# A change to a kernel

A Trainium2 kernel in Tile for eight cores. Each change is traced through the code before it is run; then its result is given, and at the end why.

## The inputs

From the reference program:

~~~python
kernel_name = 'mk_decoder_postln_d1_seqx_r4_3d5645'
~~~

The reference program's inputs, by name, type and shape, before any split over the cores:

~~~text
x: bfloat16 [8, 512, 256]
ctx_768: bfloat16 [8, 512, 192]
L0_attn_Wq: bfloat16 [256, 512]
L0_attn_Wk: bfloat16 [256, 512]
L0_attn_Wv: bfloat16 [256, 512]
L0_attn_Wo: bfloat16 [512, 256]
L0_attn_bo: bfloat16 [256]
L0_xattn_Wq: bfloat16 [256, 256]
L0_xattn_Wk: bfloat16 [192, 256]
L0_xattn_Wv: bfloat16 [192, 256]
L0_xattn_Wo: bfloat16 [256, 256]
L0_xattn_bo: bfloat16 [256]
L0_ffn_U1: bfloat16 [256, 64]
L0_ffn_V1: bfloat16 [64, 1024]
L0_ffn_b1: bfloat16 [1024]
L0_ffn_U2: bfloat16 [1024, 64]
L0_ffn_V2: bfloat16 [64, 256]
L0_ffn_b2: bfloat16 [256]
~~~

## The kernel

This version passes the check below.

~~~python
import concourse.bass as bass
import concourse.tile as tile
from concourse import mybir
from concourse.libnrt import PhysicalAddress, get_dma_mask_from_physical, logical_to_physical_core_id
from concourse.masks import make_identity
BF = mybir.dt.bfloat16
F32 = mybir.dt.float32
ACT = mybir.ActivationFunctionType
ALU = mybir.AluOpType
AX = mybir.AxisListType
ENG = mybir.EngineType
BODY = (ENG.PE, ENG.Activation, ENG.DVE, ENG.Pool, ENG.SP)
def input_shard_spec():
    b = ("core_a", "core_b", "hbm")
    return {"x": (b, None, None), "ctx_768": (b, None, None)}
def kernel(tc, ins, outs):
    nc = tc.nc
    out = outs[0]
    mm = nc.tensor.matmul
    with (
        tc.tile_pool(name="w", bufs=1) as wp,
        tc.tile_pool(name="s", bufs=2) as sp,
        tc.tile_pool(name="ps", bufs=1, space=bass.MemoryType.PSUM) as ps,
    ):
        def W(shape, name, dt=BF):
            return wp.tile(shape, dt, name=name)
        def S(shape, name, dt=BF, bufs=2):
            return sp.tile(shape, dt, name=name, bufs=bufs)
        five = ps.tile([128, 5, 512], F32, name="five")
        turn = [0]
        def big():
            turn[0] ^= 2
            return five[:, turn[0]:turn[0] + 2, :]
        def mid(shape, name, dt=F32):
            return ps.tile(shape, dt, name=name, tag="mid", bufs=3)
        ones = W([128, 128], "ones")
        nc.vector.memset(ones[:], 1.0)
        wide = ones[:].unsqueeze(1).to_broadcast([128, 4, 128])
        sel = W([128, 2], "sel")
        nc.vector.memset(sel[:], 0.0)
        nc.vector.memset(sel[0:64, 0:1], 1.0)
        nc.vector.memset(sel[64:128, 1:2], 1.0)
        zrow = W([1, 128], "zrow")
        nc.vector.memset(zrow[:], 0.0)
        ct = W([128, 4, 128], "ct")
        nc.vector.memset(ct[:], 0.0)
        pTs = [W([65, 128], f"pT{i}") for i in range(2)]
        qss = [W([65, 128], f"qs{i}") for i in range(4)]
        for b in pTs + qss:
            nc.vector.memset(b[64:65, :], 1.0)
        every = [W([128, 8, 256], f"every{t}") for t in range(4)]
        y3 = [W([128, 256], f"y3_{t}") for t in range(4)]
        xn = W([128, 4, 256], "xn")
        nc.sync.dma_start(out=xn[:], in_=ins["x"][0].rearrange("(t p) d -> p t d", p=128))
        def load(name, shape, rearr, eng, **kw):
            t = W(shape, name)
            eng.dma_start(out=t[:], in_=ins[name].rearrange(rearr, **kw))
            return t
        wk = load("L0_attn_Wk", [128, 2, 512], "(c p) h -> p c h", nc.sync, p=128)
        wv = load("L0_attn_Wv", [128, 2, 512], "(c p) h -> p c h", nc.sync, p=128)
        wq = load("L0_attn_Wq", [128, 2, 512], "(c p) h -> p c h", nc.sync, p=128)
        cn = W([128, 4, 192], "cn")
        nc.sync.dma_start(out=cn[:], in_=ins["ctx_768"][0].rearrange("(p t) d -> p t d", p=128))
        xwk = load("L0_xattn_Wk", [96, 2, 256], "(c p) h -> p c h", nc.sync, p=96)
        wo = load("L0_attn_Wo", [128, 4, 256], "(c p) h -> p c h", nc.sync, p=128)
        xwv = load("L0_xattn_Wv", [96, 2, 256], "(c p) h -> p c h", nc.sync, p=96)
        xwq = load("L0_xattn_Wq", [128, 2, 256], "(c p) h -> p c h", nc.sync, p=128)
        bo = W([128, 2, 256], "bo")
        nc.sync.dma_start(out=bo[:, 0, :], in_=ins["L0_attn_bo"][None, :].to_broadcast([128, 256]))
        nc.sync.dma_start(out=bo[:, 1, :], in_=ins["L0_xattn_bo"][None, :].to_broadcast([128, 256]))
        ident = W([128, 128], "ident")
        make_identity(nc, ident[:])
        ident = ident[:]
        mhalf = W([128, 1], "mhalf", F32)
        scr = W([128, 1], "scr", F32)
        nc.gpsimd.memset(mhalf[:], -0.5)
        nc.gpsimd.memset(scr[:], 1.0)
        nc.gpsimd.tensor_tensor(scr[:], scr[:], mhalf[:], ALU.pow)
        va = W([128, 4, 16, 17], "va")
        nc.gpsimd.memset(va[:], 1.0)
        u1 = W([128, 2, 128], "u1")
        nc.gpsimd.memset(u1[:], 0.0)
        u2 = W([128, 8, 128], "u2")
        nc.gpsimd.memset(u2[:], 0.0)
        xb = W([128, 4, 256], "xb", F32)
        nc.gpsimd.tensor_tensor(xb[:], xn[:], bo[:, 0:1, :].to_broadcast([128, 4, 256]), ALU.add)
        xwo = load("L0_xattn_Wo", [128, 2, 256], "(c p) h -> p c h", nc.gpsimd, p=128)
        nc.gpsimd.dma_start(out=u1[:, :, 0:64], in_=ins["L0_ffn_U1"].rearrange("(c p) h -> p c h", p=128))
        nc.gpsimd.dma_start(out=u2[:, :, 0:64], in_=ins["L0_ffn_U2"].rearrange("(c p) h -> p c h", p=128))
        v1 = W([65, 1024], "v1")
        nc.gpsimd.dma_start(out=v1[0:64, :], in_=ins["L0_ffn_V1"][:, :])
        nc.gpsimd.dma_start(out=v1[64:65, :], in_=ins["L0_ffn_b1"][None, :])
        v2 = W([65, 256], "v2")
        nc.gpsimd.dma_start(out=v2[0:64, :], in_=ins["L0_ffn_V2"][:, :])
        nc.gpsimd.dma_start(out=v2[64:65, :], in_=ins["L0_ffn_b2"][None, :])
        with tc.collective(replica_groups=[list(range(8))], shared_outs=[e[:] for e in every], sems=4) as cc:
            def send(t):
                for arm in tc.SwitchCoreId([ENG.Pool, ENG.SP], n=128):
                    rank = arm.logical % 8
                    root = logical_to_physical_core_id(arm.logical - rank)
                    pa = PhysicalAddress.from_phys(root)
                    mask = get_dma_mask_from_physical(arm.pa.phys, root)
                    cc.remote_dma(
                        every[t][:, rank, :], y3[t][:], remote_sem=cc.sems[t],
                        pid=pa.pnc, routing_id=pa.rid, dma_engine_mask=mask,
                    )
                    if rank == 0:
                        senders = [logical_to_physical_core_id(arm.logical + r) for r in range(8)]
                        total = sum(get_dma_mask_from_physical(p, root).bit_count() for p in senders)
                        cc.wait_inc(cc.sems[t], total, acquire=[every[t][:]])
                        nc.sync.dma_start(
                            out=out[:, t * 128:(t + 1) * 128, :].rearrange("r p d -> p r d"), in_=every[t][:]
                        )
            with tc.manual_schedule(engines={ENG.PE, ENG.Activation, ENG.DVE, ENG.Pool}):
                def idle(n):
                    for _ in range(n):
                        p = mid([128, 4, 128], "warm")
                        mm(p[:], ones[:], wide, start=True, stop=True)
                idle(6)
                masks = W([128, 8], "masks", F32)
                nc.vector.tensor_reduce(masks[:], ident.rearrange("p (h d) -> p h d", h=8), AX.X, ALU.add)
                maskb = W([128, 8], "maskb")
                nc.vector.tensor_copy(maskb[:], masks[:])
                xT = W([128, 2, 512], "xT")
                expk = W([128, 4, 512], "expk")
                eq = W([128, 4, 512], "eq")
                v = W([128, 4, 512], "v")
                for t in range(4):
                    p = mid([128, 2, 128], "xTp", BF)
                    for c in range(2):
                        nc.tensor.transpose(p[:, c, :], xn[:, t, c * 128:(c + 1) * 128], ident)
                    dst = xT[:, :, t * 128:(t + 1) * 128]
                    if t % 2:
                        nc.scalar.copy(dst, p[:])
                    else:
                        nc.vector.tensor_copy(dst, p[:])
                for t in range(4):
                    p = mid([128, 512], "kp")
                    for c in range(2):
                        mm(p[:], xT[:, c, t * 128:(t + 1) * 128], wk[:, c, :], start=c == 0, stop=c == 1)
                    nc.scalar.activation(expk[:, t, :], p[:], ACT.Exp)
                for tt in range(2):
                    p = big()
                    for i in range(2):
                        t = 2 * tt + i
                        for c in range(2):
                            mm(p[:, i, :], xT[:, c, t * 128:(t + 1) * 128], wv[:, c, :], start=c == 0, stop=c == 1)
                    if tt:
                        nc.vector.tensor_copy(v[:, 2:4, :], p)
                    else:
                        nc.scalar.copy(v[:, 0:2, :], p)
                rk = W([128, 4], "rk", F32)
                def key_sums():
                    ksp = mid([128, 4], "ksp")
                    for j in range(4):
                        for t in range(4):
                            mm(ksp[:, j:j + 1], expk[:, t, j * 128:(j + 1) * 128], ones[:, 0:1], start=t == 0, stop=t == 3)
                    nc.vector.tensor_scalar(rk[:], ksp[:], 8.0, None, ALU.mult)
                    nc.vector.reciprocal(rk[:], rk[:])
                for j in range(4):
                    p = five[:, 4, :] if j == 3 else mid([128, 512], "qp")[:]
                    for c in range(2):
                        mm(p, wq[:, c, j * 128:(j + 1) * 128], xT[:, c, :], start=c == 0, stop=c == 1)
                    nc.scalar.activation(eq[:, j, :], p, ACT.Exp)
                key_sums()
                zr = W([128, 4, 8, 1], "zr")
                def contexts():
                    ctp = mid([128, 4, 128], "ctp")
                    for j in range(4):
                        for t in range(4):
                            sl = expk[:, t, j * 128:(j + 1) * 128]
                            mm(ctp[:, j, :], v[:, t, j * 128:(j + 1) * 128], sl, start=t == 0, stop=t == 3)
                    nc.vector.tensor_copy(ct[0:64, :, 0:64], ctp[0:64, :, 0:64])
                    nc.vector.tensor_copy(ct[64:128, :, 64:128], ctp[64:128, :, 64:128])
                def query_sums():
                    zp = mid([128, 4, 8], "zp")
                    for t in range(4):
                        for j in range(4):
                            mm(zp[:, t, 2 * j:2 * j + 2], eq[:, j, t * 128:(t + 1) * 128], sel[:], start=True, stop=True)
                    with nc.allow_low_precision("bf16 normaliser"):
                        nc.vector.reciprocal(zr[:, 0:2].rearrange("p t h o -> p t (h o)"), zp[:, 0:2])
                        nc.vector.reciprocal(zr[:, 2:4].rearrange("p t h o -> p t (h o)"), zp[:, 2:4])
                contexts()
                query_sums()
                qn = W([128, 4, 4, 128], "qn")
                def queries_mm(t):
                    p = mid([128, 4, 128], "rp")
                    for h in range(8):
                        half = slice(64 * (h % 2), 64 * (h % 2) + 64)
                        mm(p[half, h // 2, :], zr[:, t, h, :].to_broadcast([128, 64]), ident, start=True, stop=True)
                    return p
                def queries(t, p):
                    nc.vector.tensor_tensor(qn[:, t], eq[:, :, t * 128:(t + 1) * 128], p[:], ALU.mult)
                cT = W([96, 2, 512], "cT")
                kT = [W([128, 512], f"kT{c}") for c in range(2)]
                kz = [[W([128, 512], f"kz{g}_{c}") for c in range(2)] for g in range(8)]
                def keys():
                    p = big()
                    for c in range(2):
                        for d in range(2):
                            mm(p[:, c, :], xwk[:, d, c * 128:(c + 1) * 128], cT[:, d, :], start=d == 0, stop=d == 1)
                    for c in range(2):
                        nc.scalar.copy(kT[c][:], p[:, c, :])
                def spread(pair, c):
                    for g in (2 * pair, 2 * pair + 1):
                        nc.vector.tensor_scalar(kz[g][c][:], kT[c][:], masks[:, g:g + 1], None, ALU.mult)
                def values_mm(t):
                    p = mid([128, 16, 16], "vxp")
                    for d in range(2):
                        mm(p[:].rearrange("p h d -> p (h d)"), cT[:, d, t * 128:(t + 1) * 128], xwv[:, d, :], start=d == 0, stop=d == 1)
                    nc.scalar.copy(va[:, t, :, 0:16], p[:])
                def stats(yp):
                    st = S([128, 6], "st", F32, 3)
                    nc.vector.bn_stats(st[:], yp)
                    mv = S([128, 2], "mv", F32, 3)
                    nc.vector.bn_aggr(mv[:], st[:])
                    rs = S([128, 1], "rs", F32, 3)
                    ve = S([128, 1], "ve", F32, 3)
                    nc.vector.tensor_scalar(ve[:], mv[:, 1:2], 1e-5, None, ALU.add)
                    nc.gpsimd.tensor_tensor(rs[:], ve[:], mhalf[:], ALU.pow)
                    return mv, rs
                def norm(dst, yp, mv, rs):
                    nc.vector.tensor_scalar(dst, yp, mv[:, 0:1], rs[:], ALU.subtract, ALU.mult)
                def transpose256(dst, src):
                    p = mid([128, 2, 128], "tp", BF)
                    for c in range(2):
                        nc.tensor.transpose(p[:, c, :], src[:, c * 128:(c + 1) * 128], ident)
                    nc.vector.tensor_copy(dst, p[:])
                x1T = W([128, 4, 2, 128], "x1T")
                qT = W([128, 2, 512], "qT")
                cws = [W([128, 256], f"cw{j}") for j in range(4)]
                y1s, mvs, x1s, x1b = {}, {}, {}, {}
                def residual1():
                    yp = five[:, 4, 0:256]
                    mm(yp, ones[0:1, :], bo[0:1, 0, :], start=True, stop=False)
                    for c in range(2):
                        mm(yp[:, c * 128:(c + 1) * 128], xT[:, c, 0:128], ident, start=False, stop=False)
                    y1s[0] = yp
                def attend_mm(t):
                    if t:
                        y1s[t] = mid([128, 256], "yp")[:]
                    for j in range(4):
                        mm(y1s[t], qn[:, t, j, :], cws[j][:], start=t > 0 and j == 0, stop=j == 3)
                def attend_sum(t):
                    if t:
                        yp = y1s[t]
                        y1s[t] = S([128, 256], "y1", F32, 4)[:]
                        nc.vector.tensor_tensor(y1s[t], yp, xb[:, t, :], ALU.add)
                    mvs[t] = stats(y1s[t])
                def attend(t):
                    attend_mm(t)
                    attend_sum(t)
                def attend_norm(t):
                    x1s[t] = S([128, 256], "x1", BF, 4)
                    norm(x1s[t][:], y1s[t], *mvs[t])
                    x1b[t] = S([128, 256], "x1b", F32, 4)
                    nc.gpsimd.tensor_tensor(x1b[t][:], x1s[t][:], bo[:, 1, :], ALU.add)
                def prefix(t):
                    transpose256(x1T[:, t], x1s[t][:])
                    yield 2
                    p = mid([128, 2, 128], "qTp")
                    for c in range(2):
                        for d in range(2):
                            mm(p[:, c, :], xwq[:, d, c * 128:(c + 1) * 128], x1T[:, t, d, :], start=d == 0, stop=d == 1)
                    nc.vector.tensor_copy(qT[:, :, t * 128:(t + 1) * 128], p[:])
                    yield 1
                ops = {}
                def score(i, b, shift=None):
                    t, s = divmod(i, 8)
                    c, pair = divmod(s, 4)
                    p = five[:, (2 * i + b) % 5, :]
                    if shift is not None:
                        rows = shift[:].unsqueeze(1).to_broadcast([16, 4, 128])
                        mm(p.rearrange("p (m n) -> p m n", m=4), pick[:, 2 * s + b, :], rows, start=True, stop=False)
                    for mc in range(4):
                        ms = slice(mc * 128, (mc + 1) * 128)
                        mm(p[:, ms], kz[2 * pair + b][c][:, ms], qT[:, c, t * 128:(t + 1) * 128], start=shift is None, stop=shift is None or mc == 3)
                def expo(i):
                    P = S([128, 2, 512], "P", BF, 4)
                    lo = min(2 * i % 5, (2 * i + 1) % 5)
                    src = five[:, 0:5:4, :] if 2 * i % 5 == 4 else five[:, lo:lo + 2, :]
                    nc.scalar.activation(P[:], src, ACT.Exp, scale=0.25)
                    return P
                def weigh(i, P):
                    t, s = divmod(i, 8)
                    if s == 0:
                        ops[t] = mid([128, 16, 17], "op")
                    for b in range(2):
                        h = 2 * s + b
                        k = 1 - b if 2 * i % 5 == 4 else b
                        for mc in range(4):
                            mm(ops[t][:, h, :], P[:, k, mc * 128:(mc + 1) * 128], va[:, mc, h, :], start=mc == 0, stop=mc == 3)
                hs = [W([128, 1024], f"h{t}", F32) for t in range(3)]
                gs = [W([128, 1024], f"g{t}") for t in range(4)]
                x2s = [W([128, 256], f"x2_{t}") for t in range(4)]
                x2Ts = [W([128, 2, 128], f"x2T{t}") for t in range(4)]
                q2s, y3s = {}, {}
                def weighted(t):
                    rec = S([128, 16, 1], "rec", F32)
                    nc.vector.reciprocal(rec[:], ops[t][:, :, 16:17])
                    on = S([128, 256], "on")
                    nc.vector.tensor_tensor(on[:].rearrange("p (h d) -> p h d", h=16), ops[t][:, :, 0:16], rec[:].to_broadcast([128, 16, 16]), ALU.mult)
                    return on
                def suffix(t):
                    on = weighted(t)
                    yield 2
                    oT = S([128, 2, 128], "oT")
                    transpose256(oT[:], on[:])
                    yield 1
                    yp = mid([128, 256], "y2p")
                    for c in range(2):
                        mm(yp[:], oT[:, c, :], xwo[:, c, :], start=c == 0, stop=c == 1)
                    y2 = S([128, 256], "y2", F32)
                    nc.vector.tensor_tensor(y2[:], yp[:], x1b[t][:], ALU.add)
                    st = stats(y2[:])
                    yield 4
                    norm(x2s[t][:], y2[:], *st)
                    yield 2
                    transpose256(x2Ts[t][:], x2s[t][:])
                    yield 2
                    pp = mid([128, 128], "pp")
                    for c in range(2):
                        mm(pp[:], u1[:, c, :], x2Ts[t][:, c, :], start=c == 0, stop=c == 1)
                    pT = pTs[t % 2]
                    nc.vector.tensor_copy(pT[0:64, :], pp[0:64, :])
                    yield 2
                    for half in range(2):
                        hp = mid([128, 512], "hp")
                        for f in range(4):
                            mm(hp[:, f * 128:(f + 1) * 128], v1[:, (4 * half + f) * 128:(4 * half + f + 1) * 128], pT[:], start=True, stop=True)
                        nc.vector.tensor_copy(hs[t][:, half * 512:(half + 1) * 512], hp[:])
                        yield 1
                def gate(t):
                    nc.scalar.activation(gs[t][:], hs[t][:], ACT.Gelu_apprx_tanh)
                def narrow_mm(t, fs):
                    for f in fs:
                        mm(q2s[t][:], u2[:, f, :], gs[t][:, f * 128:(f + 1) * 128], start=f == 0, stop=f == 7)
                def narrow(t):
                    q2s[t] = mid([128, 128], "fq")
                    narrow_mm(t, range(8))
                def residual3(t, yp):
                    mm(yp, zrow[:], bo[0:1, 1, :], start=True, stop=False)
                    for c in range(2):
                        mm(yp[:, c * 128:(c + 1) * 128], x2Ts[t][:, c, :], ident, start=False, stop=False)
                    y3s[t] = yp
                def widen(t):
                    mm(y3s[t], qss[t][:], v2[:], start=False, stop=True)
                def finish(t):
                    norm(y3[t][:], y3s[t], *mvs[t])
                chk = W([128, 128], "chk", F32)
                ok = W([128, 164], "ok")
                bad = W([1, 1], "bad", mybir.dt.int32)
                top = W([128, 36], "top")
                ksq = [W([128, 512], f"ksq{c}") for c in range(2)]
                def check_keys():
                    p = mid([128, 8, 8], "kk")
                    for c in range(2):
                        for m in range(4):
                            mm(p[:, 4 * c + m, :], ksq[c][:, m * 128:(m + 1) * 128], maskb[:], start=True, stop=True)
                    nc.vector.tensor_copy(chk[:, 0:64], p[:].rearrange("p a b -> p (a b)"))
                qsqs = [W([128, 2, 128], f"qsq{t}") for t in range(4)]
                def squares(src, dst):
                    for a, b in zip(src, dst):
                        nc.gpsimd.tensor_tensor(b[:], a[:], a[:], ALU.mult)
                def square_queries(t):
                    sl = qT[:, :, t * 128:(t + 1) * 128]
                    nc.gpsimd.tensor_tensor(qsqs[t][:], sl, sl, ALU.mult)
                def check_queries(ts):
                    p = mid([128, 3, 2, 8], "qq")
                    for k, t in enumerate(ts):
                        for c in range(2):
                            mm(p[:, k, c, :], qsqs[t][:, c, :], maskb[:], start=True, stop=True)
                    n = len(ts)
                    dst = chk[:, 64 + 16 * ts[0]:64 + 16 * (ts[0] + n)]
                    nc.vector.tensor_copy(dst, p[:, 0:n].rearrange("p k a b -> p (k a b)"))
                def check_sums():
                    for val, a, n in ((rk[:], 0, 4), (zr[:].rearrange("p t h o -> p (t h o)"), 4, 32)):
                        nc.gpsimd.tensor_scalar(top[:, a:a + n], val, 1e25, None, ALU.is_le)
                        nc.gpsimd.tensor_scalar(ok[:, a:a + n], val, 1e-30, None, ALU.is_ge)
                    nc.gpsimd.tensor_tensor(ok[:, 0:36], ok[:, 0:36], top[:], ALU.mult)
                def check_all():
                    nc.gpsimd.tensor_scalar(ok[:, 36:164], chk[:], 289.0, None, ALU.is_le)
                def verdict():
                    p = mid([1, 164], "cnt")
                    mm(p[:], ones[:, 0:1], ok[:], start=True, stop=True)
                    cnt = W([1, 1], "cnt", F32)
                    nc.vector.tensor_reduce(cnt[:], p[:], AX.X, ALU.add)
                    nc.vector.tensor_scalar(bad[:], cnt[:], 128 * 164 - 0.5, None, ALU.is_lt)
                pick = W([16, 16, 128], "pick")
                pick2 = W([8, 8, 64], "pick2")
                nkT = W([4, 128], "nkT")
                nkB = W([4, 4, 128], "nkB")
                nqT = W([8, 512], "nqT")
                def negT(dst, mx, n):
                    neg = S([128, 16], "neg")
                    nc.vector.tensor_scalar(neg[:, 0:n], mx, -1.0, None, ALU.mult)
                    p = mid([16, 128], "negp", BF)
                    nc.tensor.transpose(p[0:n, :], neg[:, 0:n], ident)
                    nc.vector.tensor_copy(dst, p[0:n, :])
                def shifted():
                    nc.vector.tensor_copy(pick[:], ident[0:16, 0:16].unsqueeze(2).to_broadcast([16, 16, 128]))
                    nc.vector.tensor_copy(pick2[:], ident[0:8, 0:8].unsqueeze(2).to_broadcast([8, 8, 64]))
                    kmx = S([128, 4], "kmx", F32)
                    for j in range(4):
                        p = mid([128, 512], "kp")
                        for c in range(2):
                            mm(p[:], wk[:, c, j * 128:(j + 1) * 128], xT[:, c, :], start=c == 0, stop=c == 1)
                        nc.vector.tensor_reduce(kmx[:, j:j + 1], p[:], AX.X, ALU.max)
                    negT(nkT[:], kmx[:], 4)
                    diag = ident[0:4, 0:4].unsqueeze(2).to_broadcast([4, 4, 128])
                    nc.vector.tensor_tensor(nkB[:], nkT[:].unsqueeze(1).to_broadcast([4, 4, 128]), diag, ALU.mult)
                    for t in range(4):
                        ts = slice(t * 128, (t + 1) * 128)
                        p = mid([128, 512], "kp")
                        mm(p[:], ones[0:4, :], nkB[:].rearrange("k j p -> k (j p)"), start=True, stop=False)
                        for c in range(2):
                            mm(p[:], xT[:, c, ts], wk[:, c, :], start=False, stop=c == 1)
                        nc.scalar.activation(expk[:, t, :], p[:], ACT.Exp)
                        p = mid([128, 512], "qp")
                        for c in range(2):
                            mm(p[:], xT[:, c, ts], wq[:, c, :], start=c == 0, stop=c == 1)
                        qmx = S([128, 8], "qmx", F32)
                        nc.vector.tensor_reduce(qmx[:], p[:].rearrange("p (h d) -> p h d", h=8), AX.X, ALU.max)
                        negT(nqT[:, ts], qmx[:], 8)
                    for j in range(4):
                        p = mid([128, 512], "qp")
                        mm(p[:], pick2[:, 2 * j:2 * j + 2, :].rearrange("p h d -> p (h d)"), nqT[:], start=True, stop=False)
                        for c in range(2):
                            mm(p[:], wq[:, c, j * 128:(j + 1) * 128], xT[:, c, :], start=False, stop=c == 1)
                        nc.scalar.activation(eq[:, j, :], p[:], ACT.Exp)
                    key_sums()
                    contexts()
                    query_sums()
                    for j in range(4):
                        p = mid([128, 256], "cwp")
                        mm(p[:], ct[:, j, :], wo[:, j, :], start=True, stop=True)
                        nc.vector.tensor_scalar(cws[j][:], p[:], rk[:, j:j + 1], None, ALU.mult)
                    residual1()
                    for t in range(4):
                        queries(t, queries_mm(t))
                        attend(t)
                        attend_norm(t)
                        for _ in prefix(t):
                            pass
                        smx = S([128, 16], "smx", F32)
                        for s in range(8):
                            c, pair = divmod(s, 4)
                            p = big()
                            for b in range(2):
                                mm(p[:, b, :], qT[:, c, t * 128:(t + 1) * 128], kz[2 * pair + b][c][:], start=True, stop=True)
                            nc.vector.tensor_reduce(smx[:, 2 * s:2 * s + 2], p, AX.X, ALU.max)
                        shift = S([16, 128], "shift")
                        negT(shift[:], smx[:], 16)
                        for i in range(8 * t, 8 * t + 8):
                            for b in range(2):
                                score(i, b, shift)
                            weigh(i, expo(i))
                        if t < 3:
                            for _ in suffix(t):
                                pass
                work = []
                clock = [0]
                def advance():
                    for item in reversed(list(work)):
                        if item[1] <= clock[0]:
                            n = next(item[0], None)
                            if n is None:
                                work.remove(item)
                            else:
                                item[1] = clock[0] + n
                    clock[0] += 1
                pt = mid([96, 2, 512], "cTp", BF)
                for c in range(2):
                    for t in range(4):
                        nc.tensor.transpose(pt[:, c, t * 128:(t + 1) * 128], cn[:, t, c * 96:(c + 1) * 96], ident)
                p = big()
                p3 = mid([128, 256], "cwp3")
                for j in range(4):
                    dst = p3[:] if j == 3 else p[:, j // 2, (j % 2) * 256:(j % 2 + 1) * 256]
                    mm(dst, ct[:, j, :], wo[:, j, :], start=True, stop=True)
                r0 = queries_mm(0)
                for j in range(3):
                    nc.scalar.mul(cws[j][:], p[:, j // 2, (j % 2) * 256:(j % 2 + 1) * 256], rk[:, j:j + 1])
                nc.vector.tensor_scalar(cws[3][:], p3[:], rk[:, 3:4], None, ALU.mult)
                queries(0, r0)
                residual1()
                attend_mm(0)
                nc.vector.tensor_copy(cT[:], pt[:])
                keys()
                attend_sum(0)
                r1 = queries_mm(1)
                queries(1, r1)
                for t in range(2):
                    values_mm(t)
                attend_norm(0)
                squares(kT, ksq)
                spread(0, 0)
                attend_mm(1)
                pre = prefix(0)
                next(pre)
                values_mm(2)
                spread(1, 0)
                next(pre)
                values_mm(3)
                spread(2, 0)
                spread(3, 0)
                for i in range(2):
                    for b in range(2):
                        score(i, b)
                score(2, 0)
                flag = []
                steps = {
                    0: lambda: (spread(0, 1), attend_sum(1)),
                    1: lambda: spread(1, 1),
                    2: lambda: (spread(2, 1), attend_norm(1)),
                    3: lambda: (spread(3, 1), work.append([prefix(1), clock[0]])),
                    4: lambda: queries(2, queries_mm(2)),
                    5: lambda: attend(2),
                    6: lambda: check_keys(),
                    7: lambda: attend_norm(2),
                    8: lambda: work.append([prefix(2), clock[0]]),
                    10: lambda: (queries(3, queries_mm(3)), square_queries(0)),
                    11: lambda: square_queries(1),
                    12: lambda: attend(3),
                    13: lambda: square_queries(2),
                    14: lambda: check_sums(),
                    15: lambda: attend_norm(3),
                    17: lambda: check_queries([0, 1, 2]),
                    18: lambda: work.append([prefix(3), clock[0]]),
                    20: lambda: square_queries(3),
                    22: lambda: check_queries([3]),
                    23: lambda: check_all(),
                    25: lambda: verdict(),
                    27: lambda: flag.append(nc.values_load(bad[0:1, 0:1], engines=BODY, min_val=0, max_val=1)),
                }
                for i in range(32):
                    t, s = divmod(i, 8)
                    P = expo(i)
                    if i + 2 < 32:
                        score(i + 2, 1)
                    if i + 3 < 32:
                        score(i + 3, 0)
                    if i in steps:
                        steps[i]()
                    advance()
                    weigh(i, P)
                    if s == 7 and t < 3:
                        g = suffix(t)
                        work.append([g, clock[0] + next(g)])
                    advance()
                def tail(on):
                    for t in range(3):
                        gate(t)
                    y2p = mid([128, 256], "y2p")
                    mm(y2p[:], ones[0:1, :], bo[0:1, 1, :], start=True, stop=False)
                    for c in range(2):
                        mm(y2p[:, c * 128:(c + 1) * 128], x1T[:, 3, c, :], ident, start=False, stop=False)
                    idle(2)
                    oT = S([128, 2, 128], "oT")
                    transpose256(oT[:], on[:])
                    residual3(0, five[:, 0, 0:256])
                    for c in range(2):
                        mm(y2p[:], oT[:, c, :], xwo[:, c, :], start=False, stop=c == 1)
                    residual3(1, five[:, 1, 0:256])
                    st = stats(y2p[:])
                    narrow(0)
                    nc.vector.tensor_copy(qss[0][0:64, :], q2s[0][0:64, :])
                    norm(x2s[3][:], y2p[:], *st)
                    narrow(1)
                    widen(0)
                    nc.scalar.copy(qss[1][0:64, :], q2s[1][0:64, :])
                    idle(1)
                    narrow(2)
                    transpose256(x2Ts[3][:], x2s[3][:])
                    widen(1)
                    nc.scalar.copy(qss[2][0:64, :], q2s[2][0:64, :])
                    pp = mid([128, 128], "pp")
                    for c in range(2):
                        mm(pp[:], u1[:, c, :], x2Ts[3][:, c, :], start=c == 0, stop=c == 1)
                    nc.vector.tensor_copy(pTs[1][0:64, :], pp[0:64, :])
                    mvs[0] = stats(y3s[0])
                    residual3(2, five[:, 2, 0:256])
                    for half in range(2):
                        hp = five[:, 3 + half, :]
                        for f in range(4):
                            mm(hp[:, f * 128:(f + 1) * 128], v1[:, (4 * half + f) * 128:(4 * half + f + 1) * 128], pTs[1][:], start=True, stop=True)
                        nc.scalar.activation(gs[3][:, half * 512:(half + 1) * 512], hp, ACT.Gelu_apprx_tanh)
                    mvs[1] = stats(y3s[1])
                    finish(0)
                    send(0)
                    widen(2)
                    y3p = mid([128, 256], "y3p")
                    residual3(3, y3p[:])
                    q2s[3] = mid([128, 128], "fq")
                    narrow_mm(3, range(4))
                    idle(1)
                    mvs[2] = stats(y3s[2])
                    finish(1)
                    send(1)
                    narrow_mm(3, range(4, 8))
                    nc.vector.tensor_copy(qss[3][0:64, :], q2s[3][0:64, :])
                    widen(3)
                    finish(2)
                    mvs[3] = stats(y3s[3])
                    send(2)
                    finish(3)
                    send(3)
                assert not work
                on = weighted(3)
                with tc.If(flag[0] == 1, preferred_fallthrough_block=False) as safe:
                    shifted()
                    tail(weighted(3))
                with safe.Else():
                    tail(on)
~~~

## The check

Each version is built for the chip and then run in the instruction-level simulator with its race detector on. The run must end, and the outputs must be finite and agree with the reference within bounds. A version can fail by a data race, a semaphore race, a deadlock, NaN or inf, wrong values, a read of memory that it has not written, or a refusal by the build. The simulator fills memory that was never written with NaN and refuses most reads of bytes that still belong to an earlier tile. Tile gives a tile its slot at its first write; tiles of one tag take their slots in the order in which the code first writes them, while other ready work may be reordered; a deadlock over slots is found when the kernel is built. The race detector takes semaphore waits and drains, with what follows from them, as order. Queue order serves between TensorE's matmuls and transposes, except in the row-tile case below; on another engine it does not order a compute instruction's write after an earlier compute instruction's read, whatever the distance. It also counts as data races, when nothing orders them, two engines on one PSUM bank and 32-partition quadrant, reads included; two matmuls from different row tiles of one tiling mode into one bank and quadrant; and two Pool instructions in which different Q7 cores both read or both write the same 16 partitions, the cores being counted from each operand's start partition. A wait on an engine's compute instruction covers its earlier compute instructions. Most reads of SBUF or PSUM bytes last written under another tensor's name are refused, padding included.

## Change 1, to the kernel above

~~~diff
--- before.py
+++ after.py
@@ -9,6 +9,7 @@
 ALU = mybir.AluOpType
 AX = mybir.AxisListType
 ENG = mybir.EngineType
+SYNC = mybir.DependencyInfo(mybir.DependencyClass.Sync, mybir.DependencyReason.DATA)
 BODY = (ENG.PE, ENG.Activation, ENG.DVE, ENG.Pool, ENG.SP)
 def input_shard_spec():
     b = ("core_a", "core_b", "hbm")
@@ -28,6 +29,30 @@
             return sp.tile(shape, dt, name=name, bufs=bufs)
         five = ps.tile([128, 5, 512], F32, name="five")
         turn = [0]
+        past, writer, reader = [], {}, {}
+        tracked = [True]
+        def touch(op, banks, write, also=()):
+            if not tracked[0]:
+                return
+            ins = op.ins
+            keep = [o for o, bs, w in past if (w or write) and not bs.isdisjoint(banks)] + [o.ins for o in also]
+            for e in (ENG.PE, ENG.Activation, ENG.DVE):
+                if e != ins.engine:
+                    tc.declare_no_dep(ins, group=f"five {e}", keep=[o for o in keep if o.engine == e], reason="other bank")
+            need = {}
+            for b in banks:
+                for o in (reader.get(b), None if write else writer.get(b)):
+                    if o is not None:
+                        need[o.name] = o
+                if write:
+                    writer[b] = ins
+                    reader.pop(b, None)
+                else:
+                    reader[b] = ins
+            for name in (n for n, o in need.items() if o.engine != ins.engine):
+                tc.add_manual_dep(ins, name, SYNC, reason="same bank")
+            tc.add_to_no_dep_group(f"five {ins.engine}", ins)
+            past.append((ins, frozenset(banks), write))
         def big():
             turn[0] ^= 2
             return five[:, turn[0]:turn[0] + 2, :]
@@ -141,14 +166,15 @@
                     nc.scalar.activation(expk[:, t, :], p[:], ACT.Exp)
                 for tt in range(2):
                     p = big()
+                    b0 = turn[0]
                     for i in range(2):
                         t = 2 * tt + i
                         for c in range(2):
-                            mm(p[:, i, :], xT[:, c, t * 128:(t + 1) * 128], wv[:, c, :], start=c == 0, stop=c == 1)
+                            touch(mm(p[:, i, :], xT[:, c, t * 128:(t + 1) * 128], wv[:, c, :], start=c == 0, stop=c == 1), {b0 + i}, True)
                     if tt:
-                        nc.vector.tensor_copy(v[:, 2:4, :], p)
+                        touch(nc.vector.tensor_copy(v[:, 2:4, :], p), {b0, b0 + 1}, False)
                     else:
-                        nc.scalar.copy(v[:, 0:2, :], p)
+                        touch(nc.scalar.copy(v[:, 0:2, :], p), {b0, b0 + 1}, False)
                 rk = W([128, 4], "rk", F32)
                 def key_sums():
                     ksp = mid([128, 4], "ksp")
@@ -160,8 +186,12 @@
                 for j in range(4):
                     p = five[:, 4, :] if j == 3 else mid([128, 512], "qp")[:]
                     for c in range(2):
-                        mm(p, wq[:, c, j * 128:(j + 1) * 128], xT[:, c, :], start=c == 0, stop=c == 1)
-                    nc.scalar.activation(eq[:, j, :], p, ACT.Exp)
+                        o = mm(p, wq[:, c, j * 128:(j + 1) * 128], xT[:, c, :], start=c == 0, stop=c == 1)
+                        if j == 3:
+                            touch(o, {4}, True)
+                    o = nc.scalar.activation(eq[:, j, :], p, ACT.Exp)
+                    if j == 3:
+                        touch(o, {4}, False)
                 key_sums()
                 zr = W([128, 4, 8, 1], "zr")
                 def contexts():
@@ -198,9 +228,9 @@
                     p = big()
                     for c in range(2):
                         for d in range(2):
-                            mm(p[:, c, :], xwk[:, d, c * 128:(c + 1) * 128], cT[:, d, :], start=d == 0, stop=d == 1)
-                    for c in range(2):
-                        nc.scalar.copy(kT[c][:], p[:, c, :])
+                            touch(mm(p[:, c, :], xwk[:, d, c * 128:(c + 1) * 128], cT[:, d, :], start=d == 0, stop=d == 1), {turn[0] + c}, True)
+                    for c in range(2):
+                        touch(nc.scalar.copy(kT[c][:], p[:, c, :]), {turn[0] + c}, False)
                 def spread(pair, c):
                     for g in (2 * pair, 2 * pair + 1):
                         nc.vector.tensor_scalar(kz[g][c][:], kT[c][:], masks[:, g:g + 1], None, ALU.mult)
@@ -209,9 +239,11 @@
                     for d in range(2):
                         mm(p[:].rearrange("p h d -> p (h d)"), cT[:, d, t * 128:(t + 1) * 128], xwv[:, d, :], start=d == 0, stop=d == 1)
                     nc.scalar.copy(va[:, t, :, 0:16], p[:])
-                def stats(yp):
+                def stats(yp, banks=None):
                     st = S([128, 6], "st", F32, 3)
-                    nc.vector.bn_stats(st[:], yp)
+                    o = nc.vector.bn_stats(st[:], yp)
+                    if banks:
+                        touch(o, banks, False)
                     mv = S([128, 2], "mv", F32, 3)
                     nc.vector.bn_aggr(mv[:], st[:])
                     rs = S([128, 1], "rs", F32, 3)
@@ -219,8 +251,10 @@
                     nc.vector.tensor_scalar(ve[:], mv[:, 1:2], 1e-5, None, ALU.add)
                     nc.gpsimd.tensor_tensor(rs[:], ve[:], mhalf[:], ALU.pow)
                     return mv, rs
-                def norm(dst, yp, mv, rs):
-                    nc.vector.tensor_scalar(dst, yp, mv[:, 0:1], rs[:], ALU.subtract, ALU.mult)
+                def norm(dst, yp, mv, rs, banks=None):
+                    o = nc.vector.tensor_scalar(dst, yp, mv[:, 0:1], rs[:], ALU.subtract, ALU.mult)
+                    if banks:
+                        touch(o, banks, False)
                 def transpose256(dst, src):
                     p = mid([128, 2, 128], "tp", BF)
                     for c in range(2):
@@ -229,30 +263,33 @@
                 x1T = W([128, 4, 2, 128], "x1T")
                 qT = W([128, 2, 512], "qT")
                 cws = [W([128, 256], f"cw{j}") for j in range(4)]
+                scaled = []
                 y1s, mvs, x1s, x1b = {}, {}, {}, {}
                 def residual1():
                     yp = five[:, 4, 0:256]
-                    mm(yp, ones[0:1, :], bo[0:1, 0, :], start=True, stop=False)
-                    for c in range(2):
-                        mm(yp[:, c * 128:(c + 1) * 128], xT[:, c, 0:128], ident, start=False, stop=False)
+                    touch(mm(yp, ones[0:1, :], bo[0:1, 0, :], start=True, stop=False), {4}, True)
+                    for c in range(2):
+                        touch(mm(yp[:, c * 128:(c + 1) * 128], xT[:, c, 0:128], ident, start=False, stop=False), {4}, True)
                     y1s[0] = yp
                 def attend_mm(t):
                     if t:
                         y1s[t] = mid([128, 256], "yp")[:]
                     for j in range(4):
-                        mm(y1s[t], qn[:, t, j, :], cws[j][:], start=t > 0 and j == 0, stop=j == 3)
+                        o = mm(y1s[t], qn[:, t, j, :], cws[j][:], start=t > 0 and j == 0, stop=j == 3)
+                        if not t:
+                            touch(o, {4}, True, scaled)
                 def attend_sum(t):
                     if t:
                         yp = y1s[t]
                         y1s[t] = S([128, 256], "y1", F32, 4)[:]
                         nc.vector.tensor_tensor(y1s[t], yp, xb[:, t, :], ALU.add)
-                    mvs[t] = stats(y1s[t])
+                    mvs[t] = stats(y1s[t], None if t else {4})
                 def attend(t):
                     attend_mm(t)
                     attend_sum(t)
                 def attend_norm(t):
                     x1s[t] = S([128, 256], "x1", BF, 4)
-                    norm(x1s[t][:], y1s[t], *mvs[t])
+                    norm(x1s[t][:], y1s[t], *mvs[t], None if t else {4})
                     x1b[t] = S([128, 256], "x1b", F32, 4)
                     nc.gpsimd.tensor_tensor(x1b[t][:], x1s[t][:], bo[:, 1, :], ALU.add)
                 def prefix(t):
@@ -274,12 +311,13 @@
                         mm(p.rearrange("p (m n) -> p m n", m=4), pick[:, 2 * s + b, :], rows, start=True, stop=False)
                     for mc in range(4):
                         ms = slice(mc * 128, (mc + 1) * 128)
-                        mm(p[:, ms], kz[2 * pair + b][c][:, ms], qT[:, c, t * 128:(t + 1) * 128], start=shift is None, stop=shift is None or mc == 3)
+                        o = mm(p[:, ms], kz[2 * pair + b][c][:, ms], qT[:, c, t * 128:(t + 1) * 128], start=shift is None, stop=shift is None or mc == 3)
+                        touch(o, {(2 * i + b) % 5}, True)
                 def expo(i):
                     P = S([128, 2, 512], "P", BF, 4)
                     lo = min(2 * i % 5, (2 * i + 1) % 5)
                     src = five[:, 0:5:4, :] if 2 * i % 5 == 4 else five[:, lo:lo + 2, :]
-                    nc.scalar.activation(P[:], src, ACT.Exp, scale=0.25)
+                    touch(nc.scalar.activation(P[:], src, ACT.Exp, scale=0.25), {2 * i % 5, (2 * i + 1) % 5}, False)
                     return P
                 def weigh(i, P):
                     t, s = divmod(i, 8)
@@ -339,14 +377,19 @@
                     q2s[t] = mid([128, 128], "fq")
                     narrow_mm(t, range(8))
                 def residual3(t, yp):
-                    mm(yp, zrow[:], bo[0:1, 1, :], start=True, stop=False)
-                    for c in range(2):
-                        mm(yp[:, c * 128:(c + 1) * 128], x2Ts[t][:, c, :], ident, start=False, stop=False)
+                    o = [mm(yp, zrow[:], bo[0:1, 1, :], start=True, stop=False)]
+                    for c in range(2):
+                        o.append(mm(yp[:, c * 128:(c + 1) * 128], x2Ts[t][:, c, :], ident, start=False, stop=False))
+                    if t < 3:
+                        for k in o:
+                            touch(k, {t}, True)
                     y3s[t] = yp
                 def widen(t):
-                    mm(y3s[t], qss[t][:], v2[:], start=False, stop=True)
+                    o = mm(y3s[t], qss[t][:], v2[:], start=False, stop=True)
+                    if t < 3:
+                        touch(o, {t}, True)
                 def finish(t):
-                    norm(y3[t][:], y3s[t], *mvs[t])
+                    norm(y3[t][:], y3s[t], *mvs[t], {t} if t < 3 else None)
                 chk = W([128, 128], "chk", F32)
                 ok = W([128, 164], "ok")
                 bad = W([1, 1], "bad", mybir.dt.int32)
@@ -477,10 +520,13 @@
                 p3 = mid([128, 256], "cwp3")
                 for j in range(4):
                     dst = p3[:] if j == 3 else p[:, j // 2, (j % 2) * 256:(j % 2 + 1) * 256]
-                    mm(dst, ct[:, j, :], wo[:, j, :], start=True, stop=True)
+                    o = mm(dst, ct[:, j, :], wo[:, j, :], start=True, stop=True)
+                    if j < 3:
+                        touch(o, {turn[0] + j // 2}, True)
                 r0 = queries_mm(0)
                 for j in range(3):
-                    nc.scalar.mul(cws[j][:], p[:, j // 2, (j % 2) * 256:(j % 2 + 1) * 256], rk[:, j:j + 1])
+                    scaled.append(nc.scalar.mul(cws[j][:], p[:, j // 2, (j % 2) * 256:(j % 2 + 1) * 256], rk[:, j:j + 1]))
+                    touch(scaled[-1], {turn[0] + j // 2}, False)
                 nc.vector.tensor_scalar(cws[3][:], p3[:], rk[:, 3:4], None, ALU.mult)
                 queries(0, r0)
                 residual1()
@@ -578,14 +624,14 @@
                     for c in range(2):
                         mm(pp[:], u1[:, c, :], x2Ts[3][:, c, :], start=c == 0, stop=c == 1)
                     nc.vector.tensor_copy(pTs[1][0:64, :], pp[0:64, :])
-                    mvs[0] = stats(y3s[0])
+                    mvs[0] = stats(y3s[0], {0})
                     residual3(2, five[:, 2, 0:256])
                     for half in range(2):
                         hp = five[:, 3 + half, :]
                         for f in range(4):
-                            mm(hp[:, f * 128:(f + 1) * 128], v1[:, (4 * half + f) * 128:(4 * half + f + 1) * 128], pTs[1][:], start=True, stop=True)
-                        nc.scalar.activation(gs[3][:, half * 512:(half + 1) * 512], hp, ACT.Gelu_apprx_tanh)
-                    mvs[1] = stats(y3s[1])
+                            touch(mm(hp[:, f * 128:(f + 1) * 128], v1[:, (4 * half + f) * 128:(4 * half + f + 1) * 128], pTs[1][:], start=True, stop=True), {3 + half}, True)
+                        touch(nc.scalar.activation(gs[3][:, half * 512:(half + 1) * 512], hp, ACT.Gelu_apprx_tanh), {3 + half}, False)
+                    mvs[1] = stats(y3s[1], {1})
                     finish(0)
                     send(0)
                     widen(2)
@@ -594,7 +640,7 @@
                     q2s[3] = mid([128, 128], "fq")
                     narrow_mm(3, range(4))
                     idle(1)
-                    mvs[2] = stats(y3s[2])
+                    mvs[2] = stats(y3s[2], {2})
                     finish(1)
                     send(1)
                     narrow_mm(3, range(4, 8))
@@ -608,7 +654,9 @@
                 assert not work
                 on = weighted(3)
                 with tc.If(flag[0] == 1, preferred_fallthrough_block=False) as safe:
+                    tracked[0] = False
                     shifted()
                     tail(weighted(3))
+                    tracked[0] = True
                 with safe.Else():
                     tail(on)
~~~

### Trace

1. Hunks in order.
- `SYNC` names a Sync-class dependency.
- `touch` with `past, writer, reader, tracked` is bookkeeping per bank of `five`.
- v products: banks {b0, b0+1}, PE write, ACT or DVE read.
- q product j=3: bank 4.
- `keys`: banks turn+c.
- `stats`, `norm`: an optional bank set.
- `residual1`, `attend_mm(0)`: bank 4, with `scaled` as an extra list.
- `score`, `expo`: banks (2i+b)%5.
- `residual3`, `widen`, `finish`: bank t for t<3.
- cw products and `scaled`: banks turn+j//2.
- tail: banks 0 to 4.
- `tracked` is switched off around the If body.
No shape, tag, slot or arithmetic changes.

2. What does `touch` remove? `declare_no_dep(ins, group=f"five {e}", keep=...)` is called for each engine of PE, ACT and DVE other than the instruction's own. By its arguments it drops edges from `ins` to earlier touched instructions of that engine, except those in `keep`. Edges to untouched instructions, to Pool, to DMA and on the same engine stay. `keep` holds earlier touches where `(w or write)` and the banks intersect, so RAW and WAR on a shared bank survive. `need` then adds manual Sync edges as well.

3. Does `need` cover every hazard on a bank? Every `write=True` call wraps a TensorE matmul, so WAW is on PE alone. A write takes `reader.get(b)`; a read takes both the last reader and the last writer. Only the last reader is stored, so two readers on different engines would have to be chained. A read finds the previous reader in `reader.get(b)` and waits for it when the engine differs, so the chain holds, and read against read on one bank is ordered too. After a write, `reader.pop(b, None)` leaves later matmuls of that bank without a manual edge. They follow, on PE, the matmul that waited, and the PSUM page of the Trainium skill states that matmuls start and complete in program order.

4. Are the bank numbers right at the start? `turn` starts at 0.
- First `big()` gives 2: v tiles 0 and 1 in banks 2, 3, read by ACT.
- Second gives 0: banks 0, 1, read by DVE `tensor_copy(v[:, 2:4, :], p)`.
- Third gives 2, for cw: j=0,1 in bank 2, j=2 in bank 3 by `j // 2`. Its writes wait on the ACT v copy.
- The muls run before `keys()` calls `big()`, so `turn[0] + j // 2` still means 2, 2, 3.
- `keys` gets 0 and writes banks 0, 1 after the DVE v copy. Its reads use the same `turn[0] + c`.
Every set matches its slice.

5. Bank 4. The j=3 q product writes it and the ACT Exp reads it: `touch(o, {4}, False)`. In the loop `o` is rebound to the activation before that call, so the ACT instruction is what is registered. `residual1` writes next and needs that Exp. `attend_mm(0)` adds, `stats(..., {4})` and `norm(..., {4})` read on DVE. `score(2, 0)` writes bank 4%5 = 4 and finds `reader[4]` = norm of `attend_norm(0)`, already traced. A wait on that norm covers the earlier `bn_stats` on DVE.

6. Does dropping edges lose a dependence through another tile? This is the sharpest question, since the group is over instructions and not over `five`. `attend_mm(0)` reads `cws[0..2]`, written by the touched ACT muls in banks 2, 3, which do not intersect {4}. The edge would be lost, but `touch(o, {4}, True, scaled)` puts `o.ins for o in also` in `keep`, and `scaled` holds all three by then. `cws[3]` comes from an untouched DVE instruction.

7. The same question for the others.
- `score` reads `kz` (untouched `spread`) and `qT` (untouched copy in `prefix`).
- `expo` writes `P`, whose slot was last read by untouched `weigh` matmuls; `weigh` itself is untouched and keeps its edge to `expo`.
- `keys` matmuls read `cT` from an untouched copy; the consumers of `kT` (`spread`, `squares`) are untouched.
- v products read `xT` from untouched copies.
- The muls read `rk`, from untouched DVE work; cw products read `ct`, likewise.
- `norm` reads `rs` from Pool, outside the groups, and `mv` on its own engine.
- `residual3` reads `x2Ts`, `widen` reads `qss[t]`, the hp matmuls read `pTs[1]`: all written by untouched copies.
- `gs[3]` is written by touched activations and read by the untouched `narrow_mm`.
No second cross pair of touched instructions appears.

8. The main loop by hand. Before it: score 0 in banks 0, 1 (after the ACT `keys` copies), score 1 in 2, 3 (after muls j=1 and j=2), score (2,0) in 4.
- i=0: `expo` reads {0,1}; score(2,1) writes 5%5=0, needing expo 0; score(3,0) writes 6%5=1, needing expo 0.
- i=2: `expo` reads {4,0}, from `five[:, 0:5:4, :]`, writers score(2,0) and score(2,1); score(4,1) writes 9%5=4, score(5,0) writes 10%5=0, both needing expo 2.
- i=13: reads {1,2}; score(15,1) writes 31%5=1, score(16,0) writes 32%5=2.
- i=29 reads {3,4}, i=30 reads {0,1}, i=31 reads {2,3}.
Each overwrite meets the activation that last read its bank.

9. The tail in Else. `residual3(0)` writes bank 0 after expo 30, `residual3(1)` bank 1 likewise, `residual3(2)` bank 2 after expo 31, hp bank 3 after expo 31 and bank 4 after expo 29. `stats(y3s[t], {t})` waits on `widen(t)`, the bank's last writer. `finish` reads the same bank on DVE. t=3 uses `mid` and passes no banks.

10. The If body. `tracked[0] = False` makes `touch` return before it declares anything, so automatic edges apply to `shifted` and its tail, and neither `reader` nor `past` gains instructions of a branch that may not run. Outside itself, Else therefore refers only to instructions before the If. Whether a manual edge may leave a block is not shown; the automatic edges from Else to those expos cross it as well.

11. Python and direction. `norm(..., *mvs[t], None if t else {4})` is legal, `mvs[t]` being a pair; `norm(..., *st)` takes the default. The parameter names shadow nothing used inside `touch`. Every manual edge points at an earlier instruction, the later one being passed as `from_inst`, so no cycle forms provided that argument means the dependent. No memory grows.

12. Weighing. The riskiest access is `attend_mm(0)` reading `cws[0..2]` across dropped edges; `touch(o, {4}, True, scaled)` closes it. Next is the reuse of a bank two scores after `expo`, closed by `reader.get(b)`. The remaining doubt is the builder's handling of manual edges out of Else and of `keep`, which no printed line settles. The forecast is a pass.

Verdict before the run: it passes the check (chance of passing: 84 in 100).

### Result

The version passed the check.

## Why change 1 passed

A near version failed with a data race:

~~~text
concourse.bass_interp.WorkerRaceCondition: Worker process crashed during simulation: 1 (exit code 1), 2 (exit code 1), 3 (exit code 1), 4 (exit code 1), 5 (exit code 1), 6 (exit code 1), 7 (exit code 1), 8 (exit code 1)
Worker 1 raised bass_rust.RaceCondition: Single-core race (core 0)
READ(cw0_346) without proper synchronization with prior op WRITE(cw0_346) which is Activation instruction #12, but this READ is only synchronized with Activation instructions through #11.
[cut]
~~~

From that version to this one:

~~~diff
--- before.py
+++ after.py
@@ -32,9 +32,9 @@
         past, writer, reader = [], {}, {}
         tracked = [True]
-        def touch(op, banks, write):
+        def touch(op, banks, write, also=()):
             if not tracked[0]:
                 return
             ins = op.ins
-            keep = [o for o, bs, w in past if (w or write) and not bs.isdisjoint(banks)]
+            keep = [o for o, bs, w in past if (w or write) and not bs.isdisjoint(banks)] + [o.ins for o in also]
             for e in (ENG.PE, ENG.Activation, ENG.DVE):
                 if e != ins.engine:
@@ -264,4 +264,5 @@
                 qT = W([128, 2, 512], "qT")
                 cws = [W([128, 256], f"cw{j}") for j in range(4)]
+                scaled = []
                 y1s, mvs, x1s, x1b = {}, {}, {}, {}
                 def residual1():
@@ -277,5 +278,5 @@
                         o = mm(y1s[t], qn[:, t, j, :], cws[j][:], start=t > 0 and j == 0, stop=j == 3)
                         if not t:
-                            touch(o, {4}, True)
+                            touch(o, {4}, True, scaled)
                 def attend_sum(t):
                     if t:
@@ -525,5 +526,6 @@
                 r0 = queries_mm(0)
                 for j in range(3):
-                    touch(nc.scalar.mul(cws[j][:], p[:, j // 2, (j % 2) * 256:(j % 2 + 1) * 256], rk[:, j:j + 1]), {turn[0] + j // 2}, False)
+                    scaled.append(nc.scalar.mul(cws[j][:], p[:, j // 2, (j % 2) * 256:(j % 2 + 1) * 256], rk[:, j:j + 1]))
+                    touch(scaled[-1], {turn[0] + j // 2}, False)
                 nc.vector.tensor_scalar(cws[3][:], p3[:], rk[:, 3:4], None, ALU.mult)
                 queries(0, r0)
~~~

The weak place is `cws`. `touch` declares no dependence between an instruction and the touched instructions of another engine, except those in `keep`, and, apart from what `also` adds, `keep` is chosen by reads and writes of banks of `five` alone. The muls that write `cws[0]` to `cws[2]` read banks 2, 2 and 3. The matmuls of `attend_mm(0)` that read those tiles write bank 4. The bank sets are disjoint, so without more the edge through `cws` goes too, although it has nothing to do with `five`.

The line that holds it is `touch(o, {4}, True, scaled)`, together with `+ [o.ins for o in also]`; `scaled` is filled by the muls before `attend_mm(0)` is called.

The near version lacks exactly these. Its message names a read of `cw0_346` whose writer is Activation instruction #12, while the reader is synchronized only through #11. That is the j=0 mul, the only writer of `cws[0]` outside the If body, against the first matmul of `attend_mm(0)`, one ACT instruction short. In the order of the code, two `xT` copies, four `expk` Exps, one `v` copy and four `eq` Exps come before it on ACT, so the mul is the twelfth and #11 is the j=3 Exp, the last reader of bank 4, for which `residual1` waits. The rule comes from the code and the message: the dropped edge is per pair of instructions, for every tile they share.

For the banks themselves, `reader.get(b)` and `writer.get(b)` put a manual `SYNC` edge on each cross-engine reuse outside the If body; the race detector found nothing there.

On a chip. No chip run of this version is shown, and a pass in the simulator leaves that open.

The trace in hindsight. The forecast was right. Step 6 decided it: it asked whether dropped edges lose a dependence through another tile and closed it with `scaled`, the very pair the near version's message names. Step 7 swept the other touched pairs and found none, which the pass agrees with. Recounted, the banks in steps 4, 5, 8 and 9 hold: 2i+b modulo 5 gives 0 and 1 for scores (2,1) and (3,0), and 1 and 2 for (15,1) and (16,0). Steps 2, 10 and 11 rested on a reading of the builder's calls that is not printed: the meaning of `keep`, manual edges leaving Else, and the direction of `add_manual_dep`. The pass settles that the build accepts them and that the simulated run orders what it needs.

To carry over. Where a change drops dependences between whole instructions because their PSUM banks differ, list every other tile that two such instructions share and at least one of them writes, and check that each such pair is kept by name or ordered by another wait.
